# A change to a kernel

A Trainium2 kernel in raw Bass. Each change is traced through the code before it is run; then its result is given, and at the end why.

## The inputs

From the reference program:

~~~python
kernel_name = 'mk_conv_preact_d2_conv_nchw512_r2_0f2770'
~~~

The reference program's inputs, by name, type and shape:

~~~text
x: float32 [2, 256, 32, 32]
L0_conv_norm_w: float32 [256]
L0_conv_norm_b: float32 [256]
L0_conv_in_proj_w: float32 [1024, 256]
L0_conv_conv_w: float32 [512, 1, 4]
L0_conv_conv_b: float32 [512]
L0_conv_x_proj_w: float32 [48, 512]
L0_conv_dt_proj_w: float32 [512, 16]
L0_conv_dt_proj_b: float32 [512]
L0_conv_A_log: float32 [512, 16]
L0_conv_D: float32 [512]
L0_conv_out_proj_w: float32 [256, 512]
L1_conv_qkv_w: float32 [768, 256]
L1_conv_dw_w: float32 [768, 1, 5, 5]
L1_conv_pw_w: float32 [96, 8, 8]
L1_conv_proj_w: float32 [256, 512]
L1_conv_bn_gamma: float32 [256]
L1_conv_bn_beta: float32 [256]
L1_conv_bn_mean: float32 [256]
L1_conv_bn_var: float32 [256]
~~~

## The kernel

This version passes the check below.

~~~python
from contextlib import ExitStack
import concourse.bass as bass
from concourse import mybir
ALU = mybir.AluOpType
ACT = mybir.ActivationFunctionType
F32 = mybir.dt.float32
BF16 = mybir.dt.bfloat16
P = 128
B = 2
C = 256
CT = C // P
HW = 32
L = HW * HW
HALF = 512
DI = 512
DT_ = DI // P
NS = 16
R = 16
XD = R + 2 * NS
KC = 4
OCT = P // NS
GT = P // OCT
NG = B * DT_
PARTS = 3
QC = 3 * C
QT = QC // P
HD = 8
PAD = 2
PW = HW + 2 * PAD
TAPS = 25
PE_TAPS = 10
DV_TAPS = TAPS - PE_TAPS
BLK = L // P
CAP = 2.0
LOG_A_CAP = 20.0
CLAMP = 10.0
EPS = 1e-5
EPS_ATT = 1e-15
def mamba_attention_kernel(nc, a, out):
    with ExitStack() as ctx:
        def sb(name, shape, dt=F32):
            return ctx.enter_context(nc.sbuf_tensor(name, shape, dt))
        def sem(name):
            return ctx.enter_context(nc.semaphore(name))
        X = sb("X", [P, B, CT, L])[:, :, :, :]
        arena = sb("arena", [P, 20480])
        mid = sb("mid", [P, 20480])
        def view(t, at, *shape):
            n = 1
            for s in shape:
                n *= s
            names = "abcd"[:len(shape)]
            pat = f"p ({' '.join(names)}) -> p {' '.join(names)}"
            return t[:, at:at + n].rearrange(pat, **dict(zip(names, shape)))
        XG = view(arena, 0, B, CT, L)
        SQ = view(arena, 4096, B, CT, L)
        RS = view(arena, 8192, B, L)
        XIN = view(arena, 10240, 2, L + KC)
        CA = view(arena, 12296, 2, L)
        XDB = view(arena, 17408, B, L)
        DTF = view(arena, 0, 3, L)
        VV = view(arena, 3072, 2, L)
        UM1 = arena[:, 19456:20480]
        DXF = view(arena, 5120, 2, L)
        dt_parts = arena[:, 7168:13312].bitcast(BF16).rearrange("p (r i l) -> p r i l", r=3, i=PARTS + 1)
        dx_parts = arena[:, 13312:16384].bitcast(BF16).rearrange("p (r i l) -> p r i l", r=2, i=PARTS)
        HT = arena[:, 16384:17408].bitcast(BF16).rearrange("p (r l) -> p r l", r=2)
        H = view(arena, 0, 4, L)
        G = view(arena, 4096, 8, L)
        stack = arena[:, 12288:20480].bitcast(BF16).rearrange("p (s k q l) -> p s k q l", s=2, k=2, q=4)
        XC = view(mid, 0, NG, L)
        SZ = view(mid, 8192, NG, L)
        BR = view(mid, 16384, B, L)
        CR = view(mid, 18432, B, L)
        PADB = arena[:, 0:B * QT * PW * PW].rearrange("p (b t y x) -> p b t y x", b=B, t=QT, y=PW)
        WT = view(arena, 15552, 2, PE_TAPS, P)
        ACC = view(arena, 18112, 2, HW, HW)
        XG2 = view(mid, 0, B, CT, L)
        QR = view(mid, 4096, 4, L)
        KT = view(mid, 8192, BLK, 4, P)
        VT = view(mid, 12288, BLK, 4, P + 1)
        TMP = view(mid, 16416, 2, L)
        WIN = sb("WIN", [P, CT, 2 * DI])
        LNB = WIN[:, :, :]
        WQ = WIN[:, :, 0:QC]
        WOUT = sb("WOUT", [P, DT_, C])
        WPR = sb("WPR", [P, 4, C])
        XPW = sb("XPW", [P, DT_, XD])
        DTW = sb("DTW", [P, DI])
        cst = sb("cst", [P, 6, P])
        GRP8, ONES, IDENT, REPB, REPC, MASK = (cst[:, i, :] for i in range(6))
        SELR = sb("SELR", [P, 4, 32])
        SELB = sb("SELB", [P, 4, P], BF16)
        SELX = X.rearrange("p b t l -> p (b t l)").bitcast(BF16).rearrange("p (g q j n) -> p g q j n", g=DT_, q=4, j=4)
        ALR = SZ[96:P].rearrange("p e l -> p (e l)").rearrange("p (o j n) -> p o j n", o=DT_ * 4, j=4)
        AC = sb("AC", [P, DI // OCT])
        COLS = sb("COLS", [P, 40])
        NW, NB = COLS[:, 0:2], COLS[:, 2:4]
        CW = COLS[:, 4:20].rearrange("p (t k) -> p t k", k=KC)
        CB, DTB, DD = COLS[:, 20:24], COLS[:, 24:28], COLS[:, 28:32]
        BNG, BNB, BNM, BNV = (COLS[:, 32 + 2 * i:34 + 2 * i] for i in range(4))
        DW = sb("DW", [P, QT, TAPS])
        PWN = sb("PWN", [P, QT, HD])
        PWB = sb("PWB", [P, QT, P])
        ST = sb("ST", [P, 4, 2, 6])
        MV = sb("MV", [P, 4, 2])
        GM = sb("GM", [P, 4])
        GV = sb("GV", [P, 4])
        GR = sb("GR", [P, 4])
        EPSC = sb("EPSC", [P, 1])
        INV = sb("INV", [P, 2])
        SHF = sb("SHF", [P, 2])
        KS = sb("KS", [P, 2])
        VKS = sb("VKS", [P, 2, 2, P])
        PS = ctx.enter_context(nc.psum_tensor("PS", [P, 8, HALF], F32))
        def pair(k):
            return PS[:, 2 * k:2 * k + 2, :].rearrange("p a b -> p (a b)")
        def bank(k, c):
            return PS[:, 2 * k + c, :]
        dt_scratch = nc.dram_tensor("dt_parts", (NG, PARTS + 1, P, L), BF16, kind="Internal").ap()
        dx_scratch = nc.dram_tensor("dx_parts", (NG, PARTS, P, L), BF16, kind="Internal").ap()
        names = """ld_x ld_c ld_w0 ld_w1 eps_set pad_set
            gn_stat gn_self gn_mu_ps gn_dev gn_v gn_var_ps gn_ln gn_rstd gn_out
            ln_mu_ps ln_cent ln_sq ln_var_ps ln_lnv ln_rstd ln_self ln_out
            ip_ps xin_rd conv_self conv_out xc_rd sz_rd
            xd_zero xd_ps xd_rd rep_ps brep_rd crep_rd
            dt_ps sp_abs sp_exp sp_ln um1_rd sp_corr sp_sum v_rd dt_rd dx_rd hi_rd dt_r dx_r mid_rd dt_lo dx_lo
            dt_st0 dt_st1 dt_st2 dx_st0 dx_st1 ld_sel ld_alr ld_x1 selx_rd ex_lim ex_rd hic_rd stk_zero stk_ld0 stk_ld1 a_exp a_rd
            bc_dt bc_dx da_rd u_rd scan_rd g_rd red_ps y_add y_rd
            op_ps op_rd x1_rd
            pwb_rd pad_zero bn_ln bn_self bn_rd qkv_ps pad_rd q_rd tr_ps kv_rd one_set
            wt_rd acc_self acc_rd cv_ps cv_rd tmp_rd vk_ps ks_rd vks_rd nd_ps den_self o_rd pr_ps pr_rd st_out""".split()
        S = {n: sem(n) for n in names}
        dt_st = [S[f"dt_st{r}"] for r in range(3)]
        dx_st = [S[f"dx_st{r}"] for r in range(2)]
        stk_ld = [S["stk_ld0"], S["stk_ld1"]]
        TILE_PS = 1
        block = ctx.enter_context(nc.Block())
        n_w0 = 0
        @block.sync
        def _(sp):
            for b in range(B):
                sp.dma_start(X[:, b], a["x"][b].rearrange("(t p) l -> p t l", p=P)).then_inc(S["ld_x"], 16)
            sp.dma_start(ALR, a["alogr"].rearrange("(z c) n -> z (c n)", z=1).broadcast_to([32, DI * NS])
                         .rearrange("p (o j n) -> p o j n", o=DT_ * 4, j=4)).then_inc(S["ld_alr"], 16)
            sp.dma_start(WIN[:, :, :], a["win"].rearrange("(t p) n -> p t n", p=P)).then_inc(S["ld_w0"], 16)
            sp.dma_start(XPW[:, :, :], a["xpw"].rearrange("(t p) n -> p t n", p=P)).then_inc(S["ld_w0"], 16)
            sp.wait_ge(S["pad_set"], 2)
            sp.dma_start(DTW[0:R, :], a["dtw"]).then_inc(S["ld_w0"], 16)
            sp.dma_start(AC[:, :], a["alog"]).then_inc(S["ld_w0"], 16)
            sp.dma_start(WOUT[:, :, :], a["wout"].rearrange("(t p) n -> p t n", p=P)).then_inc(S["ld_w0"], 16)
            sp.dma_start(WPR[:, :, :], a["wpr"].rearrange("(t p) n -> p t n", p=P)).then_inc(S["ld_w0"], 16)
            sp.dma_start(DW[:, :, :], a["dw"].rearrange("(t p) n -> p t n", p=P)).then_inc(S["ld_w0"], 16)
            sp.dma_start(PWN[:, :, :], a["pw"].rearrange("(t p) n -> p t n", p=P)).then_inc(S["ld_w0"], 16)
            sp.wait_ge(S["gn_out"], 4)
            for o in range(DT_ * 4):
                sp.dma_start(SELX[0:96, o // 4, o % 4], a["selb"][0:96]).then_inc(S["ld_sel"], 16)
            for e in range(NG):
                sp.wait_ge(S["dt_lo"], e + 1)
                sp.wait_ge(S["hic_rd"], e + 1)
                sp.dma_start(dt_scratch[e].rearrange("i p l -> p i l"), dt_parts[:, e % 3]).then_inc(dt_st[e % 3], 16)
                sp.wait_ge(S["dx_lo"], e + 1)
                sp.dma_start(dx_scratch[e].rearrange("i p l -> p i l"), dx_parts[:, e % 2]).then_inc(dx_st[e % 2], 16)
            for r in range(3):
                sp.wait_ge(dt_st[r], 16 * len(range(r, NG, 3)))
            for r in range(2):
                sp.wait_ge(dx_st[r], 16 * len(range(r, NG, 2)))
            sp.wait_ge(S["stk_zero"], 1)
            def load_stack(e, s, n):
                for k, scratch in enumerate((dt_scratch, dx_scratch)):
                    for i in range(PARTS + 1 - k):
                        sp.dma_start(stack[32 * i:32 * i + 32, s, k],
                                     scratch[e, i].rearrange("(q c) l -> c q l", c=32)).then_inc(stk_ld[s], 16)
            load_stack(0, 0, 0)
            load_stack(1, 1, 0)
            with sp.Fori(1, NG // 2) as n:
                for s in range(2):
                    sp.wait_ge(S["bc_dx"], 16 * (2 * n + s) - 16)
                    load_stack(2 * n + s, s, n)
            sp.wait_ge(S["dt_rd"], NG)
            sp.dma_start(WQ, a["wq"].rearrange("(t p) n -> p t n", p=P)).then_inc(S["ld_w1"], 16)
            sp.wait_ge(S["bc_dx"], GT * NG)
            for b in range(B):
                sp.dma_start(X[:, b], a["x"][b].rearrange("(t p) l -> p t l", p=P)).then_inc(S["ld_x1"], 16)
            for b in range(B):
                for m in range(CT):
                    sp.wait_ge(S["pr_rd"], CT * b + m + 1)
                    sp.dma_start(out[b, m * P:(m + 1) * P, :], X[:, b, m]).then_inc(S["st_out"], 16)
            sp.wait_ge(S["st_out"], 16 * B * CT)
        @block.gpsimd
        def _(pool):
            pool.memset(EPSC[:, :], EPS).then_inc(S["eps_set"], 1)
            pool.memset(XIN[:, :, 0:KC - 1], 0.0).then_inc(S["pad_set"], 1)
            pool.memset(DTW[:, :], 0.0).then_inc(S["pad_set"], 1)
            pool.memset(XDB[:, :, :], 0.0).then_inc(S["xd_zero"], 1)
            pool.wait_ge(S["ld_w0"], 128)
            pool.wait_ge(S["ld_c"], 64)
            for t in range(QT):
                pool.tensor_tensor(PWB[:, t, :].rearrange("p (g o) -> p g o", o=HD),
                                   MASK.rearrange("p (g o) -> p g o", o=HD),
                                   PWN[:, t:t + 1, :].broadcast_to([P, P // HD, HD]), ALU.mult).then_inc(S["pwb_rd"], 1)
            for i in range(NG + 2):
                if i < NG:
                    pool.wait_ge(S["sp_ln"], i + 1)
                    pool.wait_ge(S["um1_rd"], i + 1)
                    pool.tensor_tensor(LNB[:, i % 2], LNB[:, i % 2], UM1[:, :], ALU.subtract).then_inc(S["sp_corr"], 1)
                if i >= 2:
                    e = i - 2
                    pool.wait_ge(S["mid_rd"], 2 * e + 2)
                    pool.tensor_tensor(dx_parts[:, e % 2, 2], DXF[:, e % 2], dx_parts[:, e % 2, 1], ALU.subtract).then_inc(S["dx_lo"], 1)
                if 1 <= i <= NG:
                    e = i - 1
                    pool.wait_ge(S["hi_rd"], 2 * e + 2)
                    pool.tensor_tensor(DXF[:, e % 2], DXF[:, e % 2], dx_parts[:, e % 2, 0], ALU.subtract).then_inc(S["dx_r"], 1)
            for r in range(3):
                pool.wait_ge(dt_st[r], 16 * len(range(r, NG, 3)))
            for r in range(2):
                pool.wait_ge(dx_st[r], 16 * len(range(r, NG, 2)))
            pool.wait_ge(S["dt_ps"], NG)
            pool.memset(stack[96:P, :, 1], 0.0).then_inc(S["stk_zero"], 1)
            def mult_c(it, b, first):
                for t in range(GT):
                    pool.wait_ge(S["scan_rd"], GT * it + t + 1)
                    if not first or t >= 8:
                        pool.wait_ge(S["red_ps"], 4 * it + t // 4 - 1)
                    pool.tensor_tensor(G[:, t % 8], H[:, t % 4], CR[:, b], ALU.mult).then_inc(S["g_rd"], 1)
                    if t == 9 and not first:
                        gate(it - 1)
            def gate(it):
                pool.wait_ge(S["y_add"], it + 1)
                pool.wait_ge(S["sz_rd"], NG)
                pool.tensor_tensor(XC[:, it], XC[:, it], SZ[:, it], ALU.mult).then_inc(S["y_rd"], 1)
            pool.wait_ge(S["crep_rd"], B)
            mult_c(0, 0, True)
            for b in range(B):
                with pool.Fori(max(1, b * DT_), (b + 1) * DT_) as it:
                    mult_c(it, b, False)
            gate(NG - 1)
            pool.wait_ge(S["x1_rd"], B * CT)
            images = PADB.rearrange("p b t y x -> p (b t) y x")
            for edge in (slice(0, PAD), slice(PAD + HW, PW)):
                pool.memset(images[:, :, edge, :], 0.0).then_inc(S["pad_zero"], 1)
                pool.memset(images[:, :, PAD:PAD + HW, edge], 0.0).then_inc(S["pad_zero"], 1)
            pool.wait_ge(S["op_ps"], B * CT)
            pool.memset(VT[:, :, :, P:P + 1], 1.0).then_inc(S["one_set"], 1)
            pool.wait_ge(S["red_ps"], 4 * NG)
            for n in range(B * QT):
                if n >= 2:
                    pool.wait_ge(S["cv_ps"], n - 1)
                t = n % QT
                pool.tensor_tensor(WT[:, n % 2], PWB[:, t:t + 1, :].broadcast_to([P, PE_TAPS, P]),
                                   DW[:, t, 0:PE_TAPS].unsqueeze(2).broadcast_to([P, PE_TAPS, P]), ALU.mult).then_inc(S["wt_rd"], 1)
        @block.scalar
        def _(act):
            act.dma_start(cst[:, :, :], a["cst"]).then_inc(S["ld_c"], 16)
            act.dma_start(SELR[:, :, :], a["selr"]).then_inc(S["ld_c"], 16)
            act.dma_start(SELB[:, :, :], a["selb"]).then_inc(S["ld_c"], 16)
            act.dma_start(COLS[:, :], a["cols"]).then_inc(S["ld_c"], 16)
            act.wait_ge(S["eps_set"], 1)
            def group_rstd(ph):
                act.wait_ge(S["gn_var_ps"], ph + 1)
                act.activation(GR[:, :], PS[:, 1, 0:4], ACT.Ln, bias=EPSC[:, :]).then_inc(S["gn_ln"], 1)
                act.wait_ge(S["gn_ln"], ph + 1)
                act.activation(GR[:, :], GR[:, :], ACT.Exp, scale=-0.5).then_inc(S["gn_rstd"], 1)
            def pixel_rstd(ph):
                for b in range(B):
                    n = B * ph + b
                    for t in range(CT):
                        act.wait_ge(S["ln_cent"], CT * n + t + 1)
                        act.activation(SQ[:, b, t], XG[:, b, t], ACT.Square).then_inc(S["ln_sq"], 1)
                    act.wait_ge(S["ln_var_ps"], n + 1)
                    act.activation(RS[:, b], pair(2 + b), ACT.Ln, bias=EPSC[:, :]).then_inc(S["ln_lnv"], 1)
                    act.wait_ge(S["ln_lnv"], n + 1)
                    act.activation(RS[:, b], RS[:, b], ACT.Exp, scale=-0.5).then_inc(S["ln_rstd"], 1)
            group_rstd(0)
            act.wait_ge(S["ld_w0"], 128)
            act.activation(AC[:, :], AC[:, :], ACT.Exp).then_inc(S["a_exp"], 1)
            pixel_rstd(0)
            def silu_xc(e):
                act.wait_ge(S["conv_out"], e + 1)
                act.activation(XC[:, e], CA[:, e % 2], ACT.Silu, bias=CB[:, e % DT_:e % DT_ + 1]).then_inc(S["xc_rd"], 1)
            act.wait_ge(S["pad_set"], 2)
            act.wait_ge(S["selx_rd"], 4)
            for b in range(B):
                for m in range(2 * DT_):
                    k = 2 * DT_ * b + m
                    act.wait_ge(S["ip_ps"], k + 1)
                    if m < DT_:
                        e = DT_ * b + m
                        if e >= 2:
                            act.wait_ge(S["conv_out"], e - 1)
                            act.wait_ge(S["xc_rd"], e - 1)
                        act.activation(XIN[:, e % 2, KC - 1:KC - 1 + L], pair(k % 4), ACT.Copy).then_inc(S["xin_rd"], 1)
                        act.activation(CA[:, e % 2], pair(k % 4), ACT.Copy, scale=CW[:, m, KC - 1:KC]).then_inc(S["xin_rd"], 1)
                    else:
                        act.activation(SZ[:, DT_ * b + m - DT_], pair(k % 4), ACT.Silu).then_inc(S["sz_rd"], 1)
                    if 1 <= m <= DT_:
                        silu_xc(DT_ * b + m - 1)
            for b in range(B):
                act.wait_ge(S["xd_ps"], b + 1)
                act.wait_ge(S["xd_zero"], 1)
                act.activation(XDB[0:XD, b], pair(b)[0:XD, :], ACT.Copy).then_inc(S["xd_rd"], 1)
            for b in range(B):
                act.wait_ge(S["rep_ps"], 2 * b + 2)
                act.activation(CR[:, b], pair(2 * b + 1), ACT.Copy).then_inc(S["crep_rd"], 1)
            for i in range(NG + 2):
                if i < NG:
                    if i >= 3:
                        act.wait_ge(S["dt_lo"], i - 2)
                    act.wait_ge(S["v_rd"], i + 1)
                    act.activation(DTF[:, i % 3], VV[:, i % 2], ACT.Abs).then_inc(S["sp_abs"], 1)
                    act.wait_ge(S["sp_abs"], i + 1)
                    act.activation(DTF[:, i % 3], DTF[:, i % 3], ACT.Exp, scale=-1.0).then_inc(S["sp_exp"], 1)
                    if i >= 2:
                        act.wait_ge(S["dt_rd"], i - 1)
                    act.wait_ge(S["sp_exp"], i + 1)
                    act.activation(LNB[:, i % 2], DTF[:, i % 3], ACT.Ln, bias=1.0).then_inc(S["sp_ln"], 1)
                if i >= 2:
                    e = i - 2
                    act.wait_ge(S["dt_r"], e + 1)
                    act.activation(dt_parts[:, e % 3, 1], DTF[:, e % 3], ACT.Copy).then_inc(S["mid_rd"], 1)
                    act.wait_ge(S["dx_r"], e + 1)
                    act.activation(dx_parts[:, e % 2, 1], DXF[:, e % 2], ACT.Copy).then_inc(S["mid_rd"], 1)
                if 1 <= i <= NG:
                    e = i - 1
                    if e >= 3:
                        act.wait_ge(dt_st[e % 3], 16 * (e // 3))
                    if e >= 2:
                        act.wait_ge(dx_st[e % 2], 16 * (e // 2))
                        act.wait_ge(S["hic_rd"], e - 1)
                    act.wait_ge(S["dt_rd"], e + 1)
                    act.activation(HT[:, e % 2], DTF[:, e % 3], ACT.Copy).then_inc(S["hi_rd"], 1)
                    act.wait_ge(S["dx_rd"], e + 1)
                    act.activation(dx_parts[:, e % 2, 0], DXF[:, e % 2], ACT.Copy).then_inc(S["hi_rd"], 1)
            act.wait_ge(S["a_rd"], 1)
            with act.Fori(0, NG) as it:
                g = it & (DT_ - 1)
                for t in range(GT):
                    act.wait_ge(S["bc_dt"], GT * it + t + 1)
                    octave = GT * g + 4 * (t % 4) + t // 4
                    act.activation(pair(t % 2), pair(t % 2), ACT.Exp, scale=AC[:, bass.ds(octave, 1)]).then_inc(S["da_rd"], 1)
            pixel_rstd(1)
            group_rstd(1)
            act.activation(INV[:, :], BNV, ACT.Ln, bias=EPSC[:, :]).then_inc(S["bn_ln"], 1)
            act.wait_ge(S["bn_ln"], 1)
            act.activation(INV[:, :], INV[:, :], ACT.Exp, scale=-0.5).then_inc(S["bn_ln"], 1)
            def copy_kv(n, k):
                if n % 8 == 0 and n:
                    act.wait_ge(S["o_rd"], n // 2)
                if n >= 2:
                    act.wait_ge(S["tr_ps"], n - 1)
                act.activation(TMP[:, n % 2], pair(k), ACT.Copy).then_inc(S["tmp_rd"], 1)
            def evac_kv(n):
                b, w = divmod(n, 8)
                act.wait_ge(S["tr_ps"], n + 1)
                path, i = divmod(w, 4)
                src = pair(3).rearrange("p (k c) -> p k c", c=P)
                if w == 0 and b:
                    act.wait_ge(S["vk_ps"], 4 * b)
                if i < 2:
                    act.activation(KT[:, :, 2 * path + i, :], src, ACT.Relu).then_inc(S["kv_rd"], 1)
                else:
                    act.activation(VT[:, :, 2 * path + i - 2, 0:P], src, ACT.Copy).then_inc(S["kv_rd"], 1)
            act.wait_ge(S["one_set"], 1)
            act.wait_ge(S["pad_zero"], 4)
            for b in range(B):
                for t in range(QT):
                    k = QT * b + t
                    act.wait_ge(S["qkv_ps"], k + 1)
                    act.activation(PADB[:, b, t, PAD:PAD + HW, PAD:PAD + HW],
                                   pair(k % 3).rearrange("p (y x) -> p y x", x=HW), ACT.Copy).then_inc(S["pad_rd"], 1)
                    if t >= 2:
                        copy_kv(8 * b + t - 2, k % 3)
                    if t >= 3:
                        evac_kv(8 * b + t - 3)
                evac_kv(8 * b + 3)
                for t in range(QT):
                    n = QT * b + t
                    act.wait_ge(S["cv_ps"], n + 1)
                    if t < 2:
                        act.activation(QR[:, 2 + t], pair(n % 2), ACT.Relu).then_inc(S["cv_rd"], 1)
                    else:
                        copy_kv(8 * b + 4 + t - 2, n % 2)
                        evac_kv(8 * b + 4 + t - 2)
        @block.tensor
        def _(pe):
            pe.wait_ge(S["ld_c"], 64)
            def group_stats(ph):
                pe.wait_ge(S["gn_stat"], 4 * (ph + 1))
                pe.matmul(PS[:, 0, 0:4], GRP8, MV[:, :, 0], start=True, stop=True).then_inc(S["gn_mu_ps"], 1)
                pe.wait_ge(S["gn_v"], ph + 1)
                pe.matmul(PS[:, 1, 0:4], GRP8, GV[:, :], start=True, stop=True).then_inc(S["gn_var_ps"], 1)
            def pixel_stats(ph, ready, count):
                for b in range(B):
                    pe.wait_ge(ready, count * (b + 1))
                    for c in range(2):
                        for t in range(CT):
                            mm = pe.matmul(bank(b, c), ONES, XG[:, b, t, c * HALF:(c + 1) * HALF], start=(t == 0), stop=(t == CT - 1))
                    mm.then_inc(S["ln_mu_ps"], 1)
                for b in range(B):
                    pe.wait_ge(S["ln_sq"], CT * (B * ph + b + 1))
                    for c in range(2):
                        for t in range(CT):
                            mm = pe.matmul(bank(2 + b, c), ONES, SQ[:, b, t, c * HALF:(c + 1) * HALF], start=(t == 0), stop=(t == CT - 1))
                    mm.then_inc(S["ln_var_ps"], 1)
            group_stats(0)
            pe.wait_ge(S["gn_rstd"], 1)
            pe.wait_ge(S["gn_dev"], 1)
            pixel_stats(0, S["gn_out"], CT)
            pe.wait_ge(S["ln_rstd"], B)
            pe.wait_ge(S["ln_cent"], B * CT)
            pe.wait_ge(S["ld_w0"], 128)
            evac0 = []
            for b in range(B):
                pe.wait_ge(S["ln_out"], CT * (b + 1))
                for m in range(2 * DT_):
                    k = 2 * DT_ * b + m
                    if k >= 4:
                        kb, km = divmod(k - 4, 2 * DT_)
                        if km < DT_:
                            pe.wait_ge(S["xin_rd"], 2 * (DT_ * kb + km + 1))
                        else:
                            pe.wait_ge(S["sz_rd"], DT_ * kb + km - DT_ + 1)
                    for c in range(2):
                        for t in range(CT):
                            mm = pe.matmul(bank(k % 4, c), WIN[:, t, m * P:(m + 1) * P], XG[:, b, t, c * HALF:(c + 1) * HALF], start=(t == 0), stop=(t == CT - 1))
                    mm.then_inc(S["ip_ps"], 1)
            pe.wait_ge(S["sz_rd"], NG)
            for b in range(B):
                pe.wait_ge(S["xc_rd"], DT_ * (b + 1))
                for c in range(2):
                    for t in range(DT_):
                        mm = pe.matmul(bank(b, c)[0:XD, :], XPW[:, t, :], XC[:, DT_ * b + t, c * HALF:(c + 1) * HALF], start=(t == 0), stop=(t == DT_ - 1))
                mm.then_inc(S["xd_ps"], 1)
            for b in range(B):
                pe.wait_ge(S["xd_rd"], B)
                for i, rep in enumerate((REPB, REPC)):
                    for c in range(2):
                        mm = pe.matmul(bank(2 * b + i, c), rep, XDB[:, b, c * HALF:(c + 1) * HALF], start=True, stop=True)
                    mm.then_inc(S["rep_ps"], 1)
            pe.wait_ge(S["pad_set"], 2)
            for e in range(NG):
                if e < 4:
                    pe.wait_ge(S["brep_rd"] if e % 2 == 0 else S["crep_rd"], e // 2 + 1)
                else:
                    pe.wait_ge(S["v_rd"], e - 3)
                for c in range(2):
                    mm = pe.matmul(bank(e % 4, c), DTW[:, (e % DT_) * P:(e % DT_ + 1) * P], XDB[:, e // DT_, c * HALF:(c + 1) * HALF], start=True, stop=True)
                mm.then_inc(S["dt_ps"], 1)
            pe.wait_ge(S["v_rd"], NG)
            def spread(it, g, s, t, first):
                if t == 0:
                    pe.wait_ge(stk_ld[s], 112 * ((it >> 1) + 1))
                if not first or t >= 2:
                    pe.wait_ge(S["scan_rd"], GT * it + t - 1)
                for c in range(2):
                    mm = pe.matmul(bank(t % 2, c), SELX[:, g, t % 4, t // 4, :], stack[:, s, 0, t % 4, c * HALF:(c + 1) * HALF], start=True, stop=True)
                mm.then_inc(S["bc_dt"], 1)
                if not first or t >= 1:
                    pe.wait_ge(S["u_rd"], GT * it + t)
                for c in range(2):
                    mm = pe.matmul(bank(2, c), SELX[:, g, t % 4, t // 4, :], stack[:, s, 1, t % 4, c * HALF:(c + 1) * HALF], start=True, stop=True)
                mm.then_inc(S["bc_dx"], 1)
            def state_sum(it, k, first):
                pe.wait_ge(S["g_rd"], GT * it + 4 * k + 4)
                if k == 0 and not first:
                    pe.wait_ge(S["y_add"], it)
                for c in range(2):
                    for q in range(4):
                        mm = pe.matmul(bank(3, c)[32 * q:32 * q + 32, :], SELR[:, k, :], G[:, (4 * k + q) % 8, c * HALF:(c + 1) * HALF],
                                       start=(k == 0), stop=(k == 3))
                mm.then_inc(S["red_ps"], 1)
            def group(it, s, first):
                g = 0 if first else it & (DT_ - 1)
                for t in range(GT):
                    spread(it, g, s, t, first)
                    if t == 2 and not first:
                        state_sum(it - 1, 3, False)
                    if t >= 6 and t % 4 == 2:
                        state_sum(it, t // 4 - 1, first)
            pe.wait_ge(S["ld_sel"], 16 * DT_ * 4)
            pe.wait_ge(S["selx_rd"], 4)
            group(0, 0, True)
            with pe.Fori(0, NG // 2 - 1) as n:
                group(2 * n + 1, 1, False)
                group(2 * n + 2, 0, False)
            group(NG - 1, 1, False)
            state_sum(NG - 1, 3, False)
            for b in range(B):
                pe.wait_ge(S["y_rd"], DT_ * (b + 1))
                for m in range(CT):
                    k = CT * b + m
                    if b == 0 and m == 0:
                        pe.wait_ge(S["scan_rd"], GT * NG)
                        pe.wait_ge(S["u_rd"], GT * NG)
                        pe.wait_ge(S["y_add"], NG)
                    for c in range(2):
                        for t in range(DT_):
                            mm = pe.matmul(bank(k, c), WOUT[:, t, m * P:(m + 1) * P], XC[:, DT_ * b + t, c * HALF:(c + 1) * HALF], start=(t == 0), stop=(t == DT_ - 1))
                    mm.then_inc(S["op_ps"], 1)
            pe.wait_ge(S["op_rd"], B * CT)
            pixel_stats(1, S["op_rd"], CT)
            pe.wait_ge(S["ln_rstd"], 2 * B)
            pe.wait_ge(S["ln_cent"], 2 * B * CT)
            group_stats(1)
            pe.wait_ge(S["gn_rstd"], 2)
            pe.wait_ge(S["ld_w1"], 16)
            def to_pixels(n):
                pe.wait_ge(S["tmp_rd"], n + 1)
                if n >= 1:
                    pe.wait_ge(S["kv_rd"], n)
                for j in range(BLK):
                    mm = pe.transpose(bank(3, j // 4)[:, (j % 4) * P:(j % 4 + 1) * P], TMP[:, n % 2, j * P:(j + 1) * P], IDENT)
                mm.then_inc(S["tr_ps"], 1)
            for b in range(B):
                pe.wait_ge(S["gn_out"], 4 + CT * (b + 1))
                if b:
                    pe.wait_ge(S["pr_rd"], CT * b)
                for t in range(QT):
                    k = QT * b + t
                    if t >= 3:
                        pe.wait_ge(S["pad_rd"], k - 2)
                        if t == 5:
                            pe.wait_ge(S["tmp_rd"], 8 * b + 1)
                    for c in range(2):
                        for u in range(CT):
                            mm = pe.matmul(bank(k % 3, c), WQ[:, u, t * P:(t + 1) * P], XG2[:, b, u, c * HALF:(c + 1) * HALF], start=(u == 0), stop=(u == CT - 1))
                    mm.then_inc(S["qkv_ps"], 1)
                for i in range(4):
                    to_pixels(8 * b + i)
                for t in range(QT):
                    n = QT * b + t
                    pe.wait_ge(S["wt_rd"], n + 1)
                    if t < 2:
                        pe.wait_ge(S["pad_rd"], QT * (b + 1))
                    elif t < 4:
                        pe.wait_ge(S["cv_rd"], 2 * b + t - 1)
                    else:
                        pe.wait_ge(S["tmp_rd"], 8 * b + 4 + t - 3)
                    for c in range(2):
                        for k in range(PE_TAPS):
                            dy, dx = divmod(k, 5)
                            pe.matmul(bank(n % 2, c), WT[:, n % 2, k, :],
                                      PADB[:, b, t, dy + 16 * c:dy + 16 * c + 16, dx:dx + HW], start=(k == 0), stop=False)
                        pe.wait_ge(S["acc_rd"], n + 1)
                        mm = pe.matmul(bank(n % 2, c), PWB[:, t, :], ACC[:, n % 2, 16 * c:16 * c + 16, :], start=False, stop=True)
                    mm.then_inc(S["cv_ps"], 1)
                    if t >= 3:
                        to_pixels(8 * b + 4 + t - 3)
                to_pixels(8 * b + 7)
                for w in range(4):
                    n = 4 * b + w
                    if w == 0:
                        pe.wait_ge(S["kv_rd"], 8 * (b + 1))
                    for j in range(BLK):
                        mm = pe.matmul(PS[:, 6, 0:P + 1], KT[:, j, w, :], VT[:, j, w, :], start=(j == 0), stop=(j == BLK - 1))
                    mm.then_inc(S["vk_ps"], 1)
                    pe.wait_ge(S["vks_rd"], 2 * n + 2)
                    if w == 0:
                        pe.wait_ge(S["q_rd"], 2 * (b + 1))
                        pe.wait_ge(S["cv_rd"], 2 * (b + 1))
                        pe.wait_ge(S["tmp_rd"], 8 * (b + 1))
                    if n >= 1:
                        pe.wait_ge(S["o_rd"], n)
                    for i in range(2):
                        for c in range(2):
                            mm = pe.matmul(bank(i, c), VKS[:, n % 2, i, :], QR[:, w, c * HALF:(c + 1) * HALF], start=True, stop=True)
                        mm.then_inc(S["nd_ps"], 1)
                pe.wait_ge(S["o_rd"], 4 * (b + 1))
                for m in range(CT):
                    for c in range(2):
                        for w in range(4):
                            mm = pe.matmul(bank(m, c), WPR[:, w, m * P:(m + 1) * P], QR[:, w, c * HALF:(c + 1) * HALF], start=(w == 0), stop=(w == 3))
                    mm.then_inc(S["pr_ps"], 1)
        @block.vector
        def _(dve):
            def group_norm(ph, dst):
                for i in range(4):
                    b, t = divmod(i, CT)
                    if ph == 0:
                        if t == 0:
                            dve.wait_ge(S["ld_x"], 32)
                    for c in range(2):
                        dve.bn_stats(ST[:, i, c, :], X[:, b, t, c * HALF:(c + 1) * HALF]).then_inc(S["gn_self"], 1)
                    dve.wait_ge(S["gn_self"], 14 * ph + 2 * i + 2)
                    dve.bn_aggr(MV[:, i, :], ST[:, i, :, :]).then_inc(S["gn_stat"], 1)
                dve.wait_ge(S["gn_mu_ps"], ph + 1)
                dve.tensor_copy(GM[:, :], PS[:, 0, 0:4]).then_inc(S["gn_self"], 1)
                dve.wait_ge(S["gn_self"], 14 * ph + 9)
                dve.tensor_tensor(GV[:, :], MV[:, :, 0], GM[:, :], ALU.subtract).then_inc(S["gn_dev"], 1)
                dve.wait_ge(S["gn_dev"], ph + 1)
                dve.tensor_tensor(GV[:, :], GV[:, :], GV[:, :], ALU.mult).then_inc(S["gn_self"], 1)
                dve.wait_ge(S["gn_self"], 14 * ph + 10)
                dve.tensor_tensor(GV[:, :], GV[:, :], MV[:, :, 1], ALU.add).then_inc(S["gn_v"], 1)
                dve.wait_ge(S["gn_rstd"], ph + 1)
                for i in range(4):
                    b, t = divmod(i, CT)
                    ins = dve.tensor_scalar(dst[:, b, t], X[:, b, t], GM[:, i:i + 1], GR[:, i:i + 1], ALU.subtract, ALU.mult)
                    if ph == 0:
                        ins.then_inc(S["gn_self"], 1)
                        dve.wait_ge(S["gn_self"], 11 + i)
                        ins = dve.tensor_scalar(dst[:, b, t], dst[:, b, t], CLAMP, -CLAMP, ALU.min, ALU.max)
                    ins.then_inc(S["gn_out"], 1)
            def pixel_norm(ph):
                for b in range(B):
                    n = B * ph + b
                    dve.wait_ge(S["ln_mu_ps"], n + 1)
                    for t in range(CT):
                        dve.tensor_tensor(XG[:, b, t], XG[:, b, t], pair(b), ALU.subtract).then_inc(S["ln_cent"], 1)
                for b in range(B):
                    n = B * ph + b
                    dve.wait_ge(S["ln_rstd"], n + 1)
                    for t in range(CT):
                        i = 2 * CT * b + 2 * t + 8 * ph
                        if ph == 1:
                            i = 8 + 2 * CT * b + 2 * t
                        dve.wait_ge(S["ln_cent"], CT * n + t + 1)
                        dve.tensor_tensor(XG[:, b, t], XG[:, b, t], RS[:, b], ALU.mult).then_inc(S["ln_self"], 1)
                        dve.wait_ge(S["ln_self"], i + 1)
                        if ph == 0:
                            dve.tensor_scalar(XG[:, b, t], XG[:, b, t], NW[:, t:t + 1], NB[:, t:t + 1], ALU.mult, ALU.add).then_inc(S["ln_self"], 1)
                            dve.wait_ge(S["ln_self"], i + 2)
                            dve.tensor_scalar(XG[:, b, t], XG[:, b, t], CLAMP, -CLAMP, ALU.min, ALU.max).then_inc(S["ln_out"], 1)
                        else:
                            dve.tensor_scalar(XG[:, b, t], XG[:, b, t], CLAMP, -CLAMP, ALU.min, ALU.max).then_inc(S["ln_self"], 1)
                            dve.wait_ge(S["ln_self"], i + 2)
                            dve.wait_ge(S["ld_x1"], 32)
                            dve.tensor_tensor(X[:, b, t], X[:, b, t], XG[:, b, t], ALU.add).then_inc(S["x1_rd"], 1)
            dve.wait_ge(S["ld_c"], 64)
            group_norm(0, XG)
            dve.wait_ge(S["ld_alr"], 16)
            dve.wait_ge(S["gn_out"], 4)
            for j in range(4):
                dve.scalar_tensor_tensor(out=SELX[96:P].rearrange("p g q j n -> p (g q) j n")[:, :, j, :], in0=ALR[:, :, j, :], scalar=LOG_A_CAP,
                                         in1=SELB[96:P, j:j + 1, :].broadcast_to([32, DT_ * 4, P]), op0=ALU.is_le, op1=ALU.mult).then_inc(S["selx_rd"], 1)
            pixel_norm(0)
            dve.wait_ge(S["a_exp"], 1)
            dve.tensor_scalar(AC[:, :], AC[:, :], -1.0, None, ALU.mult).then_inc(S["a_rd"], 1)
            for e in range(NG):
                m = e % DT_
                dve.wait_ge(S["xin_rd"], 2 * e + 2)
                for k in range(KC - 1):
                    if k:
                        dve.wait_ge(S["conv_self"], 2 * e + k)
                    ins = dve.scalar_tensor_tensor(out=CA[:, e % 2], in0=XIN[:, e % 2, k:k + L], scalar=CW[:, m, k:k + 1], in1=CA[:, e % 2], op0=ALU.mult, op1=ALU.add)
                    ins.then_inc(S["conv_out"] if k == KC - 2 else S["conv_self"], 1)
            for b in range(B):
                dve.wait_ge(S["rep_ps"], 2 * b + 1)
                dve.tensor_copy(BR[:, b], pair(2 * b)).then_inc(S["brep_rd"], 1)
            for i in range(NG + 2):
                if i < NG:
                    dve.wait_ge(S["dt_ps"], i + 1)
                    if i >= 2:
                        dve.wait_ge(S["sp_abs"], i - 1)
                        dve.wait_ge(S["dt_rd"], i - 1)
                    dve.tensor_scalar(VV[:, i % 2], pair(i % 4), DTB[:, i % DT_:i % DT_ + 1], None, ALU.add).then_inc(S["v_rd"], 1)
                    if i >= 1:
                        dve.wait_ge(S["sp_corr"], i)
                    dve.wait_ge(S["sp_exp"], i + 1)
                    dve.tensor_scalar(UM1[:, :], DTF[:, i % 3], 1.0, 1.0, ALU.add, ALU.subtract).then_inc(S["um1_rd"], 1)
                if i >= 2:
                    e = i - 2
                    dve.wait_ge(S["mid_rd"], 2 * e + 1)
                    dve.tensor_tensor(dt_parts[:, e % 3, 2], DTF[:, e % 3], dt_parts[:, e % 3, 1], ALU.subtract).then_inc(S["dt_lo"], 1)
                if 1 <= i <= NG:
                    e = i - 1
                    dve.wait_ge(S["sp_corr"], e + 1)
                    dve.scalar_tensor_tensor(out=DTF[:, e % 3], in0=LNB[:, e % 2], scalar=0.0, in1=DTF[:, e % 3], op0=ALU.min, op1=ALU.add).then_inc(S["sp_sum"], 1)
                    dve.wait_ge(S["sp_sum"], e + 1)
                    dve.scalar_tensor_tensor(out=DTF[:, e % 3], in0=VV[:, e % 2], scalar=0.0, in1=DTF[:, e % 3], op0=ALU.max, op1=ALU.add).then_inc(S["dt_rd"], 1)
                    dve.wait_ge(S["dt_rd"], e + 1)
                    if e >= 2:
                        dve.wait_ge(S["dx_lo"], e - 1)
                    dve.tensor_tensor(DXF[:, e % 2], DTF[:, e % 3], XC[:, e], ALU.mult).then_inc(S["dx_rd"], 1)
                    dve.wait_ge(S["hi_rd"], 2 * e + 1)
                    dve.wait_ge(S["dx_rd"], e + 1)
                    dve.tensor_tensor(DTF[:, e % 3], DTF[:, e % 3], HT[:, e % 2], ALU.subtract).then_inc(S["dt_r"], 1)
                    if e >= 3:
                        dve.wait_ge(dt_st[e % 3], 16 * (e // 3))
                    dve.tensor_scalar(dt_parts[:, e % 3, 3], HT[:, e % 2], CAP, 0.0, ALU.subtract, ALU.max).then_inc(S["ex_lim"], 1)
                    dve.wait_ge(S["ex_lim"], e + 1)
                    dve.scalar_tensor_tensor(out=dt_parts[:, e % 3, 3], in0=HT[:, e % 2], scalar=63.0 / 64, in1=dt_parts[:, e % 3, 3],
                                             op0=ALU.mult, op1=ALU.min).then_inc(S["ex_rd"], 1)
                    dve.wait_ge(S["ex_rd"], e + 1)
                    dve.tensor_tensor(dt_parts[:, e % 3, 0], HT[:, e % 2], dt_parts[:, e % 3, 3], ALU.subtract).then_inc(S["hic_rd"], 1)
            def take_u(it, b, t, first):
                dve.wait_ge(S["bc_dx"], GT * it + t + 1)
                if not first or t >= 4:
                    dve.wait_ge(S["g_rd"], GT * it + t - 3)
                dve.tensor_tensor(H[:, t % 4], pair(2), BR[:, b], ALU.mult).then_inc(S["u_rd"], 1)
            def scan(it, t):
                dve.wait_ge(S["da_rd"], GT * it + t + 1)
                dve.wait_ge(S["u_rd"], GT * it + t + 1)
                dve.tensor_tensor_scan(H[:, t % 4], pair(t % 2), H[:, t % 4], 0.0, ALU.mult, ALU.add).then_inc(S["scan_rd"], 1)
            def add_skip(it, g):
                dve.wait_ge(S["red_ps"], 4 * it + 4)
                dve.scalar_tensor_tensor(out=XC[:, it], in0=XC[:, it], scalar=DD[:, bass.ds(g, 1)], in1=pair(3), op0=ALU.mult, op1=ALU.add).then_inc(S["y_add"], 1)
            def group(it, first):
                b = 0 if first else (it >> 2) & 1
                for t in range(GT):
                    take_u(it, b, t, first)
                    if t:
                        scan(it, t - 1)
                    elif not first:
                        scan(it - 1, GT - 1)
                    if t == 5 and not first:
                        add_skip(it - 1, (it - 1) & (DT_ - 1))
            dve.wait_ge(S["stk_zero"], 1)
            dve.wait_ge(S["brep_rd"], B)
            group(0, True)
            with dve.Fori(1, NG) as it:
                group(it, False)
            scan(NG - 1, GT - 1)
            add_skip(NG - 1, DT_ - 1)
            for k in range(B * CT):
                dve.wait_ge(S["op_ps"], k + 1)
                dve.tensor_scalar(XG[:, k // CT, k % CT], pair(k), CLAMP, -CLAMP, ALU.min, ALU.max).then_inc(S["op_rd"], 1)
            pixel_norm(1)
            dve.wait_ge(S["x1_rd"], B * CT)
            group_norm(1, XG2)
            dve.wait_ge(S["bn_ln"], 2)
            dve.tensor_tensor(INV[:, :], INV[:, :], BNG, ALU.mult).then_inc(S["bn_self"], 1)
            dve.wait_ge(S["bn_self"], 1)
            dve.tensor_tensor(SHF[:, :], BNM, INV[:, :], ALU.mult).then_inc(S["bn_self"], 1)
            dve.wait_ge(S["bn_self"], 2)
            dve.tensor_tensor(SHF[:, :], BNB, SHF[:, :], ALU.subtract).then_inc(S["bn_rd"], 1)
            dve.wait_ge(S["bn_rd"], 1)
            for b in range(B):
                for t in range(2):
                    dve.wait_ge(S["pad_rd"], QT * b + t + 1)
                    dve.tensor_scalar(QR[:, t].rearrange("p (y x) -> p y x", x=HW), PADB[:, b, t, PAD:PAD + HW, PAD:PAD + HW], 0.0, None, ALU.max).then_inc(S["q_rd"], 1)
                for t in range(QT):
                    n = QT * b + t
                    dve.wait_ge(S["pad_rd"], n + 1)
                    if n >= 2:
                        dve.wait_ge(S["cv_ps"], n - 1)
                    for i in range(DV_TAPS):
                        dy, dx = divmod(PE_TAPS + i, 5)
                        win, w = PADB[:, b, t, dy:dy + HW, dx:dx + HW], DW[:, t, PE_TAPS + i:PE_TAPS + i + 1]
                        if i == 0:
                            ins = dve.tensor_scalar(ACC[:, n % 2], win, w, None, ALU.mult)
                        else:
                            dve.wait_ge(S["acc_self"], (DV_TAPS - 1) * n + i)
                            ins = dve.scalar_tensor_tensor(out=ACC[:, n % 2], in0=win, scalar=w, in1=ACC[:, n % 2], op0=ALU.mult, op1=ALU.add)
                        ins.then_inc(S["acc_rd"] if i == DV_TAPS - 1 else S["acc_self"], 1)
                for w in range(4):
                    n = 4 * b + w
                    dve.wait_ge(S["vk_ps"], n + 1)
                    if n >= 2:
                        dve.wait_ge(S["nd_ps"], 2 * n - 2)
                    dve.tensor_copy(KS[:, n % 2:n % 2 + 1], PS[:, 6, P:P + 1]).then_inc(S["ks_rd"], 1)
                    dve.tensor_tensor(VKS[:, n % 2, 0, :], PS[:, 6, 0:P], MASK, ALU.mult).then_inc(S["vks_rd"], 1)
                    dve.wait_ge(S["ks_rd"], n + 1)
                    dve.tensor_scalar(VKS[:, n % 2, 1, :], MASK, KS[:, n % 2:n % 2 + 1], None, ALU.mult).then_inc(S["vks_rd"], 1)
                    dve.wait_ge(S["nd_ps"], 2 * n + 2)
                    dve.tensor_scalar(TMP[:, 0], pair(1), EPS_ATT, None, ALU.add).then_inc(S["den_self"], 1)
                    dve.wait_ge(S["den_self"], 2 * n + 1)
                    dve.reciprocal(TMP[:, 0], TMP[:, 0]).then_inc(S["den_self"], 1)
                    dve.wait_ge(S["den_self"], 2 * n + 2)
                    dve.tensor_tensor(QR[:, w], pair(0), TMP[:, 0], ALU.mult).then_inc(S["o_rd"], 1)
                for m in range(CT):
                    dve.wait_ge(S["pr_ps"], CT * b + m + 1)
                    dve.tensor_scalar(X[:, b, m], X[:, b, m], SHF[:, m:m + 1], None, ALU.add).then_inc(S["bn_rd"], 1)
                    dve.wait_ge(S["bn_rd"], CT * b + m + 2)
                    dve.scalar_tensor_tensor(out=X[:, b, m], in0=pair(m), scalar=INV[:, m:m + 1], in1=X[:, b, m], op0=ALU.mult, op1=ALU.add).then_inc(S["pr_rd"], 1)
def constants():
    import numpy as np
    p = np.arange(P)
    same_head = (p[:, None] // HD == p[None, :] // HD).astype(np.float32)
    cst = np.zeros((P, 6, P), np.float32)
    cst[:, 0] = same_head / HD
    cst[:, 1] = 1.0 / C
    cst[:, 2] = np.eye(P, dtype=np.float32)
    for n in range(NS):
        cst[R + n, 3, n::NS] = 1.0
        cst[R + NS + n, 4, n::NS] = 1.0
    cst[:, 5] = same_head
    selr = np.zeros((P, 4, 32), np.float32)
    selb = np.zeros((P, 4, P), np.float32)
    for j in range(4):
        for d in range(OCT):
            selr[d * NS:(d + 1) * NS, j, OCT * j + d] = 1.0
            for i in range(PARTS + 1):
                selb[32 * i + OCT * j + d, j, d * NS:(d + 1) * NS] = 1.0
    return cst, selr, selb
def kernel(**inputs):
    import numpy as _np
    import concourse.bacc as _bacc
    from concourse import mybir as _mybir
    from concourse.bass_utils import run_bass_kernel_spmd as _run
    v = {n.replace("L0_conv_", "a_").replace("L1_conv_", "b_"): _np.asarray(t) for n, t in inputs.items()}
    by_tile = lambda t: t.reshape(-1, P).T
    by_role = lambda t: t.reshape(C // HD, 3, HD, -1).swapaxes(0, 1).reshape(QC, -1)
    cst, selr, selb = constants()
    cols = _np.concatenate([
        by_tile(v["a_norm_w"]), by_tile(v["a_norm_b"]),
        v["a_conv_w"].reshape(DT_, P, KC).swapaxes(0, 1).reshape(P, DT_ * KC),
        by_tile(v["a_conv_b"]), by_tile(v["a_dt_proj_b"]), by_tile(v["a_D"]),
        by_tile(v["b_bn_gamma"]), by_tile(v["b_bn_beta"]), by_tile(v["b_bn_mean"]), by_tile(v["b_bn_var"])], axis=1)
    laid = {
        "x": v["x"].reshape(B, C, L),
        "win": v["a_in_proj_w"].T, "xpw": v["a_x_proj_w"].T, "dtw": v["a_dt_proj_w"].T,
        "alogr": v["a_A_log"], "alog": v["a_A_log"].reshape(DI // OCT, P).T, "wout": v["a_out_proj_w"].T,
        "wq": by_role(v["b_qkv_w"]).T, "wpr": v["b_proj_w"].T,
        "dw": by_role(v["b_dw_w"]),
        "pw": v["b_pw_w"].reshape(C // HD, 3, HD, HD).transpose(1, 0, 3, 2).reshape(QC, HD),
        "cols": cols, "cst": cst, "selr": selr, "selb": selb.astype(_mybir.dt.np(BF16)),
    }
    nc = _bacc.Bacc("TRN2", target_bir_lowering=False, num_devices=1)
    arrays, args = {}, {}
    for name, t in laid.items():
        t = _np.ascontiguousarray(t)
        arrays[f"in_{name}"] = t
        args[name] = nc.dram_tensor(f"in_{name}", t.shape, _mybir.dt.from_np(t.dtype), kind="ExternalInput").ap()
    out = nc.dram_tensor("out_0", (B, C, L), F32, kind="ExternalOutput").ap()
    mamba_attention_kernel(nc, args, out)
    r = _run(nc, [arrays], core_ids=[0])
    return r.results[0]["out_0"].reshape(B, C, HW, HW)
~~~

## The check

Each version is built for the chip and then run in the instruction-level simulator with its race detector on. The run must end, and the outputs must be finite and agree with the reference within bounds. A version can fail by a data race, a semaphore race, a deadlock, NaN or inf, wrong values, a read of memory that it has not written, or a refusal by the build. The simulator fills memory that was never written with NaN and refuses most reads of bytes that still belong to an earlier tile.

## Change 1, to the kernel above

~~~diff
--- before.py
+++ after.py
@@ -451,33 +451,35 @@
             def spread(it, g, s, t, first):
                 if t == 0:
                     pe.wait_ge(stk_ld[s], 112 * ((it >> 1) + 1))
+                if not first or t >= 1:
+                    pe.wait_ge(S["u_rd"], GT * it + t)
+                for c in range(2):
+                    mm = pe.matmul(bank(2, c), SELX[:, g, t % 4, t // 4, :], stack[:, s, 1, t % 4, c * HALF:(c + 1) * HALF], start=True, stop=True)
+                mm.then_inc(S["bc_dx"], 1)
                 if not first or t >= 2:
                     pe.wait_ge(S["scan_rd"], GT * it + t - 1)
                 for c in range(2):
                     mm = pe.matmul(bank(t % 2, c), SELX[:, g, t % 4, t // 4, :], stack[:, s, 0, t % 4, c * HALF:(c + 1) * HALF], start=True, stop=True)
                 mm.then_inc(S["bc_dt"], 1)
-                if not first or t >= 1:
-                    pe.wait_ge(S["u_rd"], GT * it + t)
-                for c in range(2):
-                    mm = pe.matmul(bank(2, c), SELX[:, g, t % 4, t // 4, :], stack[:, s, 1, t % 4, c * HALF:(c + 1) * HALF], start=True, stop=True)
-                mm.then_inc(S["bc_dx"], 1)
-            def state_sum(it, k, first):
-                pe.wait_ge(S["g_rd"], GT * it + 4 * k + 4)
-                if k == 0 and not first:
+            def state_sum(it, k, c, first):
+                if c == 0:
+                    pe.wait_ge(S["g_rd"], GT * it + 4 * k + 4)
+                if k == 0 and c == 0 and not first:
                     pe.wait_ge(S["y_add"], it)
-                for c in range(2):
-                    for q in range(4):
-                        mm = pe.matmul(bank(3, c)[32 * q:32 * q + 32, :], SELR[:, k, :], G[:, (4 * k + q) % 8, c * HALF:(c + 1) * HALF],
-                                       start=(k == 0), stop=(k == 3))
-                mm.then_inc(S["red_ps"], 1)
+                for q in range(4):
+                    mm = pe.matmul(bank(3, c)[32 * q:32 * q + 32, :], SELR[:, k, :], G[:, (4 * k + q) % 8, c * HALF:(c + 1) * HALF],
+                                   start=(k == 0), stop=(k == 3))
+                if c:
+                    mm.then_inc(S["red_ps"], 1)
             def group(it, s, first):
                 g = 0 if first else it & (DT_ - 1)
                 for t in range(GT):
                     spread(it, g, s, t, first)
-                    if t == 2 and not first:
-                        state_sum(it - 1, 3, False)
-                    if t >= 6 and t % 4 == 2:
-                        state_sum(it, t // 4 - 1, first)
+                    if t in (2, 3):
+                        if not first:
+                            state_sum(it - 1, 3, t - 2, False)
+                    elif t % 4 >= 2:
+                        state_sum(it, t // 4 - 1, t % 4 - 2, first)
             pe.wait_ge(S["ld_sel"], 16 * DT_ * 4)
             pe.wait_ge(S["selx_rd"], 4)
             group(0, 0, True)
@@ -485,7 +487,8 @@
                 group(2 * n + 1, 1, False)
                 group(2 * n + 2, 0, False)
             group(NG - 1, 1, False)
-            state_sum(NG - 1, 3, False)
+            for c in range(2):
+                state_sum(NG - 1, 3, c, False)
             for b in range(B):
                 pe.wait_ge(S["y_rd"], DT_ * (b + 1))
                 for m in range(CT):
~~~

### Trace

1. The hunks in order.
 - `spread`: the dx matmuls (PSUM pair 2, `stack[:, s, 1]`, wait `u_rd`, increment `bc_dx`) move ahead of the dt matmuls (pair `t % 2`, `stack[:, s, 0]`, wait `scan_rd`, increment `bc_dt`). The t=0 wait on `stk_ld[s]` stays at the top.
 - `state_sum`: takes `c`; the `g_rd` and `y_add` waits sit on c=0, and the `red_ps` increment on c=1. It touches banks 6 and 7, `G` and `SELR`.
 - `group`: half sums are issued at t=2,3 (previous block's k=3), 6,7 (k=0), 10,11 (k=1) and 14,15 (k=2).
 - Tail: two calls for k=3 of the last block.

2. Constants: OCT = 128/16 = 8, GT = 16, NG = 8, BLK = 8. `load_stack` issues 4 + 3 = 7 DMAs, so 112 per slot load. The `stk_ld` threshold is unchanged and still matches.

3. Could the swapped `spread` deadlock against the vector queue? Vector order is u(t), scan(t-1).
 - Trip it=0, t=0: neither wait applies. dx(0), then dt(0).
 - t=1: dx(1) waits `u_rd` 1, which is u(0), needing only dx(0). dt(1) has no wait.
 - t=2: dx(2) waits u(1). dt(2) waits `scan_rd` 1, scan(0), which needs `da_rd` 1 from dt(0) and u(0).
 - Middle, it=1, t=0: dx waits `u_rd` 16, which is u(15) of block 0. dt waits `scan_rd` 15, scan(14) of block 0, which vector issues right after u(15) and which needs dt(14).
 - Last, it=7, t=15: dx waits `u_rd` 127, dt waits `scan_rd` 126, scan(13).
 Every wait points at work fed by earlier matmuls, so no cycle arises here.

4. PSUM reuse in `spread`. Pair 2 is overwritten by dx(t) after u(t-1) has read it: `pe.wait_ge(S["u_rd"], GT * it + t)`. Pair `t % 2` was last read by scan(t-2), and `pe.wait_ge(S["scan_rd"], GT * it + t - 1)` still stands directly before the dt matmuls. The waits travelled with their matmuls, which closes the bank question.

5. Who else reads `bc_dt` and `bc_dx`? Scalar waits `bc_dt` before the Exp, and vector waits `bc_dx` in `take_u`; each guards its own bank. The sync queue also waits on `bc_dx` in two places:
 - `sp.wait_ge(S["bc_dx"], 16 * (2 * n + s) - 16)` before `load_stack(2 * n + s, s, n)`;
 - `sp.wait_ge(S["bc_dx"], GT * NG)` before the reload of `X`.
 Does `bc_dx` still mean that all reads of the stack slot are over?

6. First trip of that loop: n=1, s=0, threshold 16*2 - 16 = 16. The sixteenth increment comes from dx(15) of block 0, which uses slot 0. Before the change dt(15) of block 0 preceded dx(15) on the tensor queue, and matmuls complete in program order (the Trainium skill's TensorE page), so count 16 covered both reads. Now dt(15) follows dx(15):
 - dx(15): `mm.then_inc(S["bc_dx"], 1)` makes `bc_dx` 16;
 - PE then waits `scan_rd` 14 (scan(13));
 - dt(15) reads `stack[:, 0, 0, 3, :]`, both halves.
 Meanwhile sync passes 16 and issues `stack[32*i:32*i+32, 0, 0] <- scratch[2, i]`, which covers all q, q=3 included, on all 128 partitions. Those are the bytes dt(15) reads.

7. Does anything else order that DMA after dt(15)? Other sync waits before the loop are `dt_st`, `dx_st` and `stk_zero`, all set before block 0 begins. `stk_ld[0]` at 224 holds PE at block 2, later than dt(15) of block 0, so it orders only the reads of the new contents. `scan_rd` 14 is held by PE, not by sync. Nothing closes the pair: a write after read, unordered, on SBUF.
 The window is real in time as well. dx(15) needs only u(14), while dt(15) also needs scan(13), which vector issues after u(14). The DMA may be in flight during a 1024-column scan and the two dt matmuls.

8. The pattern repeats. n=1, s=1: threshold 32 is met by dx(15) of block 1, with dt(15) of block 1 still to read slot 1. Last, n=3, s=1: threshold 96 is met by dx(15) of block 5, slot 1 likewise. Six reloads are affected.

9. Second sync wait: 128 is met by dx(15) of block 7. The reload writes `X[:, b]`, and `SELX` is `X` viewed as bf16 (4096 fp32 = 8192 bf16 = 4*4*4*128). dt(15) of block 7 reads `SELX[:, 3, 3, 3, :]`, the last 128 bf16, inside `X[:, 1]`. The same missing order appears there.

10. Split `state_sum`: does any wait lose its partner? Block it: c=0 of k=0 at t=6 waits `g_rd` 16it+4 and `y_add` it; c=1 at t=7 follows on the same queue. `red_ps` rises once per k after c=1, so counts stay 4 per block. Pool's G(8) waits `red_ps` 4it+1, issued after spread(7), which needs u(6) and scan(5), and u(6) needs G(2). No cycle. `add_skip` of the previous block, at vector t=5, needs `red_ps` 4it, issued after spread(3). spread(6) needs u(5) and scan(4), both ahead of `add_skip`; then c=0 waits `y_add`. This closes.

11. Accumulation: c=0 writes bank 6 and c=1 bank 7, four quadrants each. With `start=(k == 0)` the zero region is one bank by the written quadrants (the Trainium skill's PSUM page), so one half's start cannot clear the other's bits. `add_skip` reads pair 3 after the c=1 increment, with c=0 earlier on the in-order PE queue. G slots are freed only by that same increment. The tail issues c=0 then c=1, bringing `red_ps` to 32 as `4 * NG` expects.

12. Weighing. The split sums and PSUM reuse hold. The reorder leaves `bc_dx` as the release of a stack slot although a later matmul still reads that slot's dt half. The first unordered pair is the reload of slot 0 for block 2 against dt(15) of block 0; the `X` reload against `SELX` comes later. The race detector should report it before any value is compared. Block 2's or mixed dt values would be the secondary symptom. The forecast is a data race.

Verdict before the run: it fails with a data race (chance of passing: 4 in 100).

### Result

The version failed with a data race.

~~~text
RaceCondition: Single-core race (core 0)
WRITE(arena) without proper synchronization with prior op READ(arena) which is PE instruction #205, but this WRITE is only synchronized with PE instructions through #204. The current op is SDMA packets on HWDGE queue of SP (qSPDynamicHW) engines 0,1,2,3,4,5,6,7,8,9,10,11,12,13,14,15 (#57 on engine 0).
Prior Instruction I-1457 :  PE Matmult wait:S[scan_rd]>=14 out=[dt.float32@PS_set+1024:[[4096, 128], [1, 512]]] in=[dt.bfloat16@arena_set+27648:[[40960, 128], [1, 512]], dt.bfloat16@X_set+1920:[[8192, 128], [1, 128]]] start_tensor_calc=True stop_tensor_calc=True tile_size=(128, 128) tile_position=(0, 0) 
Current Instruction I-157 :  SP DMACopy out=[dt.bfloat16@arena_set+24576:[[40960, 32], [1024, 4], [1, 1024]], R64[SP_bcreg0_lo:SP_bcreg0_hi]] in=[dt.bfloat16@dt_parts_set:R[SP_tmp_155][[1024, 32], [32768, 4], [1, 1024]], R64[SP_bcreg0_lo:SP_bcreg0_hi]] queue=qSPDynamicHW mode=Copy oob_is_err=True cce_op=AluOpType.bypass single_packet=False ant_dge_precooked=True  update:S[stk_ld0]+=16
~~~

## Trying a fix

Step 6 found this fault. PE #205 is the c=0 half of dt(15), block 0 (`scan_rd` 14, `arena` 27648 = 24576 + 3*1024). The `stk_ld0` DMA, I-157, is ordered only through #204. Both sync waits must count `bc_dt`; step 9 gives the `X` twin.

~~~diff
--- before.py
+++ after.py
@@ -176,9 +176,9 @@
             with sp.Fori(1, NG // 2) as n:
                 for s in range(2):
-                    sp.wait_ge(S["bc_dx"], 16 * (2 * n + s) - 16)
+                    sp.wait_ge(S["bc_dt"], 16 * (2 * n + s) - 16)
                     load_stack(2 * n + s, s, n)
             sp.wait_ge(S["dt_rd"], NG)
             sp.dma_start(WQ, a["wq"].rearrange("(t p) n -> p t n", p=P)).then_inc(S["ld_w1"], 16)
-            sp.wait_ge(S["bc_dx"], GT * NG)
+            sp.wait_ge(S["bc_dt"], GT * NG)
             for b in range(B):
                 sp.dma_start(X[:, b], a["x"][b].rearrange("(t p) l -> p t l", p=P)).then_inc(S["ld_x1"], 16)
~~~

`bc_dt` also rises sixteen times a block, so thresholds 16 to 96 and 128 stay right, and each now follows dt(15), with dx(15) ahead of it in PE order. Sync releases later, but dt(15) of block 0 needs only scan(13), while the new slot is awaited at block 2, so no cycle forms. The remaining risk is a hidden fault in the split sums, whose counts and banks hold on recount. Chance of passing: 94 in 100.

The patched version passed the check.

The run confirms that the patch cures the fault; the patched version was not run on a chip. The changed line for `X` was not tested alone. Each reload gives up its overlap with dt(15). "dt(15) needs only scan(13)" is false: it also queues behind dx(15), which needs u(14), and the t=14 half sum's `g_rd` 12. "must count `bc_dt`" is too strong: `da_rd` at the same thresholds follows dt(15) too.

## Why change 1 failed

The deciding rule is from the Trainium skill's TensorE page: matmuls complete in program order, so a count covers matmuls up to the one that increments it. Before the change dx came last, so its count covered both reads.

A chip could be harmed too: no semaphore holds the DMA back from bytes PE has yet to read.

The trace in hindsight. The forecast of a data race was right. Step 6 decided it: "Now dt(15) follows dx(15)".

Step 7 has two false statements, neither changing the finding. "Other sync waits before the loop are `dt_st`, `dx_st` and `stk_zero`" omits `pad_set`, `gn_out`, `dt_lo`, `hic_rd` and `dx_lo`, none of which covers dt(15). "dx(15) needs only u(14)" is wrong: it also queues behind dt(14), which waits `scan_rd` 13, and behind the half sum at t=14, which waits `g_rd` 12.

The other five reloads (step 8) and the `X` reload (step 9) are not named by the message and were not run as separate failures. The patched version moves their waits to `bc_dt` as well.

To carry over. When matmul groups on the tensor queue are swapped, find every wait on their semaphores in other queues, and check that a count used to release a buffer still comes from the last matmul that reads it, or from work ordered after that matmul.
